# A change to a kernel

A Trainium2 kernel in raw Bass. Each change is traced through the code before it is run; then its result is given, and at the end why.

## The inputs

The reference program's inputs, by name, type and shape:

~~~text
L0_attn_u: float32 [4, 1024, 256]
L0_attn_log_neg_real: float32 [64]
L0_attn_imag: float32 [64]
L0_attn_B_mat: float32 [64, 256]
L0_attn_C_mat: float32 [256, 64]
L0_attn_D: float32 [256]
L0_attn_gamma: float32 [256]
L0_attn_beta: float32 [256]
L0_ffn_gate_w: float32 [64, 256]
L0_ffn_gate_bias: float32 [64]
L0_ffn_eg_w: float32 [64, 128, 256]
L0_ffn_eu_w: float32 [64, 128, 256]
L0_ffn_ed_w: float32 [64, 256, 128]
L0_ffn_sg_w: float32 [256, 256]
L0_ffn_su_w: float32 [256, 256]
L0_ffn_sd_w: float32 [256, 256]
L1_attn_Wq: float32 [256, 1024]
L1_attn_bq: float32 [1024]
L1_attn_Wk: float32 [256, 1024]
L1_attn_bk: float32 [1024]
L1_attn_Wv: float32 [256, 1024]
L1_attn_bv: float32 [1024]
L1_attn_Wo: float32 [1024, 256]
L1_attn_bo: float32 [256]
L1_ffn_w_gate: int32 [768, 256]
L1_ffn_w_up: int32 [768, 256]
L1_ffn_w_down: int32 [256, 768]
~~~

## The kernel

This version passes the check below. Parts that the changes do not touch are left out, as marked.

~~~python
from contextlib import ExitStack
import concourse.bass as bass
from concourse import mybir
ALU = mybir.AluOpType
ACT = mybir.ActivationFunctionType
AX = mybir.AxisListType
F32 = mybir.dt.float32
BF16 = mybir.dt.bfloat16
I32 = mybir.dt.int32
P = 128
BATCH, SEQ, D = 4, 1024, 256
T = BATCH * SEQ
NT = T // P
DC = D // P
NS = 64
E, GROUPS, TOPG, TOPK = 64, 8, 4, 6
EG = E // GROUPS
INTER = 128
NSH = 2
SLOT_BLOCKS = T * TOPK // P + E
SLOTS = SLOT_BLOCKS * P
FILLS, ZERO_ROW = 16, 1024
H, C = 16, 64
HC = H * C
HID = 768
HT = HID // P
EPS = 1e-5
LOG_SEQ = 10
TWO_PI_HI, TWO_PI_MID, TWO_PI_LO = 6.28125, 0.0019350051879882812, 3.019916050561733e-07
ROUND_MAGIC = 12582912.0
INV_TWO_PI = 0.15915494309189535
def view(ap, dims, offset=0):
    return bass.AP(tensor=ap.tensor, offset=ap.offset + offset, ap=[list(ap.ap[0])] + [list(d) for d in dims])
def wait(eng, sem, value):
    if isinstance(value, int) and value <= 0:
        return
    eng.wait_ge(sem, value)
def settle(eng, sem):
    eng.sem_inc(sem, 1)
class Chain:
    def __init__(self, eng, sem):
        self.eng, self.sem, self.n = eng, sem, 0
    def __call__(self, ins):
        self.mark(ins)
        self.join()
    def mark(self, ins):
        self.n += 1
        ins.then_inc(self.sem, 1)
    def join(self):
        self.eng.wait_ge(self.sem, self.n)
class Alloc:
    def __init__(self, nc, ctx, tag):
        self.nc, self.ctx, self.tag = nc, ctx, tag
    def sb(self, name, shape, dt=F32):
        return self.ctx.enter_context(self.nc.sbuf_tensor(f"{self.tag}_{name}", shape, dt))
    def ps(self, name, shape=(P, 512), dt=F32):
        return self.ctx.enter_context(self.nc.psum_tensor(f"{self.tag}_{name}", list(shape), dt))
    def sem(self, name):
        return self.ctx.enter_context(self.nc.semaphore(f"{self.tag}_{name}"))
def tokens(ap):
    return ap.rearrange("(n p) d -> p n d", p=P)
# ... lines 62 to 92 left out
def normalise_and_score(nc, k, io, scratch):
    with ExitStack() as ctx:
# ... lines 95 to 106 left out
        PER = NT // 4
        with nc.Block() as block:
            @block.sync
            def _(sp):
                for q in range(4):
                    sp.dma_start(k.x[:, q * PER:(q + 1) * PER, :],
                                 tokens(io["u"])[:, q * PER:(q + 1) * PER, :]).then_inc(x_in[q], 16)
                sp.dma_start(gate_wT[:], io["gate_wT"].rearrange("(c p) e -> p c e", p=P)).then_inc(w_in, 16)
                sp.dma_start(k.gate_bias[:], io["gate_bias"].partition_broadcast(P)).then_inc(w_in, 16)
                sp.wait_ge(zeroed, 1)
                fill = scratch["slot_x"].rearrange("(q p s) d -> q p (s d)", q=FILLS, p=P)
                for q in range(FILLS):
                    sp.dma_start(fill[q].rearrange("p (r n) -> p r n", n=ZERO_ROW),
                                 view(k.zeros[:], [[0, SLOTS * D // (FILLS * P * ZERO_ROW)], [1, ZERO_ROW]])
                                 ).then_inc(k.slots_filled, 16)
# ... lines 122 to 136 left out
            def _(pool):
                nc.gpsimd.memset(k.zeros[:], 0.0).then_inc(zeroed, 1)
                c = Chain(pool, pool_step)
                pool.wait_ge(moments, NT)
                c(nc.gpsimd.tensor_scalar(rstd[:], mv[:, :, 1], EPS, None, ALU.add))
                nc.gpsimd.tensor_tensor(rstd[:], rstd[:], k.minus_half[:], ALU.pow).then_inc(pow_done, 1)
            @block.tensor
            def _(pe):
                def score(n):
                    pe.wait_ge(evacuated, n + 1)
                    for c in range(DC):
                        ins = nc.tensor.matmul(logits[:, n, :], k.xnT[:, c, n * P:(n + 1) * P], gate_wT[:, c, :],
                                               start=(c == 0), stop=(c == DC - 1), skip_group_check=True)
                    ins.then_inc(logit_done, 1)
# ... lines 151 to 161 left out
            def _(act):
                for n in range(NT):
                    act.wait_ge(turned, n + 1)
                    nc.scalar.copy(k.xnT[:, :, n * P:(n + 1) * P], tr[n % 2][:]).then_inc(evacuated, 1)
                for q in range(4):
                    act.wait_ge(logit_done, NT)
                    nc.scalar.activation(k.score[:, q * 8:(q + 1) * 8, :], logits[:, q * 8:(q + 1) * 8, :],
                                         ACT.Sigmoid).then_inc(score_done, 1)
                act.wait_ge(score_done, 4)
# ... lines 171 to 199 left out
            def _(pool):
                nc.gpsimd.memset(keep[:], 1.0).then_inc(masks, 1)
                nc.gpsimd.memset(keep_t[:], 1.0).then_inc(masks, 1)
                pool.wait_ge(masks, 2)
                nc.gpsimd.memset(view(keep[:], [[E, NT]]), 0.0).then_inc(masks, 1)
                nc.gpsimd.memset(keep_t[:, :, 0], 0.0).then_inc(masks, 1)
# ... lines 206 to 294 left out
def recurrence_and_shared(nc, k, io, scratch):
    with ExitStack() as ctx:
# ... lines 297 to 322 left out
        NW = 11
        HALF = SEQ // 512
        with nc.Block() as block:
            @block.sync
            def _(sp):
                for h in range(2):
                    half = slice(h * NS, (h + 1) * NS)
                    sp.dma_start(vec[half, 0:1], io["log_neg_real"]).then_inc(w_in, 16)
                    sp.dma_start(vec[half, 1:2], io["imag"]).then_inc(w_in, 16)
                    sp.dma_start(cT[half, :], io["cT"]).then_inc(w_in, 16)
                    sp.dma_start(bT[:, :, half], io["bT"].rearrange("(c p) n -> p c n", p=P)).then_inc(w_in, 16)
                for dst, name in ((d1, "D"), (gamma, "gamma"), (beta, "beta")):
                    sp.dma_start(dst[:], io[name].partition_broadcast(P)).then_inc(w_in, 16)
                sp.dma_start(sgT[:], io["sgT"].rearrange("(c p) i -> p c i", p=P)).then_inc(w_in, 16)
                sp.dma_start(suT[:], io["suT"].rearrange("(c p) i -> p c i", p=P)).then_inc(w_in, 16)
                sp.dma_start(sdT[:], io["sdT"].rearrange("(c p) h -> p c h", p=P)).then_inc(w_in, 16)
            W_ALL = 16 * 14
# ... lines 340 to 431 left out
                def shared(q):
                    for i in range(NSH):
                        n = q * NSH + i
                        dve.wait_ge(silu_done, n + 1)
                        wait(dve, sy_done, 4 * (q - 1))
                        v.tensor_tensor(sh[:, q % 2, i, :], sg[:, n % 2, :], ups[:], ALU.mult).then_inc(sh_done, 1)
                def add_shared(n):
                    dve.wait_ge(sy_done, n + 1)
                    dve.wait_ge(pool_step, NT + 1)
                    v.tensor_tensor(k.x[:, n, :], k.x[:, n, :], y[n % 2][:], ALU.add).then_inc(sy_free, 1)
# ... lines 442 to 477 left out
            def _(pe):
                pe.wait_ge(w_in, W_ALL)
                def states_in(b):
                    for h in range(HALF):
                        n = b * HALF + h
                        wait(pe, z_free, n - 1)
                        for c in range(DC):
                            ins = nc.tensor.matmul(z[h][:], bT[:, c, :], k.xnT[:, c, n * 512:(n + 1) * 512],
                                                   start=(c == 0), stop=(c == DC - 1))
                        ins.then_inc(z_done, 1)
# ... lines 488 to 497 left out
                def up(q):
                    for i in range(NSH):
                        n = q * NSH + i
                        wait(pe, sh_done, n)
                        for dst, w in ((ups, suT), (gps, sgT)):
                            for c in range(DC):
                                ins = nc.tensor.matmul(dst[:], w[:, c, i * P:(i + 1) * P],
                                                       k.xnT[:, c, q * 512:(q + 1) * 512],
                                                       start=(c == 0), stop=(c == DC - 1))
                        ins.then_inc(g_done, 1)
                def down(q):
                    pe.wait_ge(sh_done, NSH * (q + 1))
                    for j in range(4):
                        n = 4 * q + j
                        wait(pe, sy_free, n - 1)
                        for i in range(NSH):
                            ins = nc.tensor.matmul(y[n % 2][:], sh[:, q % 2, i, j * P:(j + 1) * P], sdT[:, i, :],
                                                   start=(i == 0), stop=(i == NSH - 1))
                        ins.then_inc(sy_done, 1)
# ... lines 517 to 522 left out
def routed_experts(nc, k, io, scratch):
    RING = 8
    TURNS = SLOT_BLOCKS // RING
    with ExitStack() as ctx:
# ... lines 527 to 541 left out
        pool_settled, sp_settled = a.sem("pool_settled"), a.sem("sp_settled")
        def done(i, j):
            return i * RING + (j + 1)
        def block_loop(eng, blocks):
            blocks(0)
            with eng.Fori(1, TURNS) as i:
                blocks(i)
        with nc.Block() as block:
            @block.gpsimd
            def _(pool):
                def blocks(i):
                    for j in range(RING):
                        b = i * RING + j
                        wait(pool, w_in[j], i * 16)
                        pool.tensor_copy(wi[j][:], k.weight_row[:, bass.ds(b, 1)]).then_inc(idx_ready, 1)
                        pool.wait_ge(idx_ready, done(i, j))
                        wait(pool, y_done, done(i, j) - RING)
                        settle(pool, pool_settled)
                        pool.indirect_dma_start(w[j][:], None, weights,
                                                bass.IndirectOffsetOnAxis(ap=wi[j][:], axis=0)).then_inc(w_in[j], 16)
                block_loop(pool, blocks)
            @block.tensor
            def _(pe):
                def turn(j, i):
                    pe.wait_ge(x_in[j], i * 16 + 16)
                    wait(pe, xT_ready, done(i, j) - 2)
                    for c in range(DC):
                        ins = nc.tensor.transpose(tr[j % 2][:, c, :], xr[j][:, c * P:(c + 1) * P], k.ident[:])
                    ins.then_inc(turned, 1)
                def up(j, i):
                    pe.wait_ge(xT_ready, done(i, j))
                    pe.wait_ge(w_in[j], i * 16 + 16)
                    wait(pe, hid_ready, done(i, j) - 2)
                    for s in range(2):
                        for c in range(DC):
                            ins = nc.tensor.matmul(gu[j % 2][:, s, :], w[j][:, (2 * s + c) * P:(2 * s + c + 1) * P],
                                                   xT[j][:, c, :], start=(c == 0), stop=(c == DC - 1))
                    ins.then_inc(gu_done, 1)
                def down(j, i):
                    pe.wait_ge(hid_ready, done(i, j))
                    wait(pe, y_ready, done(i, j) - 2)
                    nc.tensor.matmul(yp[j % 2][:], hid[j][:], w[j][:, 2 * D:3 * D], start=True,
                                     stop=True).then_inc(y_done, 1)
                def blocks(i):
                    for j in range(RING + 2):
                        if j < RING:
                            turn(j, i)
                        if 1 <= j <= RING:
                            up(j - 1, i)
                        if j >= 2:
                            down(j - 2, i)
                block_loop(pe, blocks)
            @block.scalar
            def _(act):
                def blocks(i):
                    for j in range(RING + 1):
                        if j < RING:
                            act.wait_ge(gu_done, done(i, j))
                            wait(act, hid_ready, done(i, j) - RING)
                            nc.scalar.activation(gate[j][:], gu[j % 2][:, 0, :], ACT.Silu).then_inc(gate_ready, 1)
                        if j >= 1:
                            act.wait_ge(y_done, done(i, j - 1))
                            wait(act, y_out[j - 1], i * 16)
                            nc.scalar.copy(yo[j - 1][:], yp[(j - 1) % 2][:]).then_inc(y_ready, 1)
                block_loop(act, blocks)
            @block.vector
            def _(dve):
                def blocks(i):
                    for j in range(RING + 1):
                        if j < RING:
                            dve.wait_ge(turned, done(i, j))
                            wait(dve, gu_done, done(i, j) - RING)
                            nc.vector.tensor_copy(xT[j][:], tr[j % 2][:]).then_inc(xT_ready, 1)
                        if j >= 1:
                            dve.wait_ge(gate_ready, done(i, j - 1))
                            wait(dve, y_done, done(i, j - 1) - RING)
                            nc.vector.tensor_tensor(hid[j - 1][:], gate[j - 1][:], gu[(j - 1) % 2][:, 1, :],
                                                    ALU.mult).then_inc(hid_ready, 1)
                block_loop(dve, blocks)
            @block.sync
            def _(sp):
                blocks_of = lambda t: scratch[t].rearrange("(b p) d -> p b d", p=P)
                def load(i, j):
                    wait(sp, turned, done(i, j) - RING)
                    settle(sp, sp_settled)
                    sp.dma_start(xr[j][:].unsqueeze(1), blocks_of("slot_x")[:, bass.ds(i * RING + j, 1), :]
                                 ).then_inc(x_in[j], 16)
                def store(i, j):
                    sp.wait_ge(y_ready, done(i, j))
                    settle(sp, sp_settled)
                    sp.dma_start(blocks_of("slot_out")[:, bass.ds(i * RING + j, 1), :], yo[j][:].unsqueeze(1)
                                 ).then_inc(y_out[j], 16)
# ... lines 634 to 643 left out
def combine(nc, k, io, scratch):
    with ExitStack() as ctx:
        a = Alloc(nc, ctx, "cmb")
        RING = 4
# ... lines 648 to 658 left out
            def _(pool):
                for n in range(NT):
                    wait(pool, summed, n - RING + 1)
                    for j in range(TOPK):
                        pool.indirect_dma_start(y[n % RING][:, j, :], None, scratch["slot_out"],
                                                bass.IndirectOffsetOnAxis(ap=k.slot[:, n, j:j + 1], axis=0)
                                                ).then_inc(y_in[n % RING], 16)
                c = Chain(pool, pool_step)
                pool.wait_ge(moments, NT)
                c(nc.gpsimd.tensor_scalar(rstd[:], mv[:, :, 1], EPS, None, ALU.add))
                nc.gpsimd.tensor_tensor(rstd[:], rstd[:], k.minus_half[:], ALU.pow).then_inc(pow_done, 1)
# ... lines 670 to 697 left out
            def _(pe):
                for n in range(NT):
                    pe.wait_ge(xn_done, n + 1)
                    wait(pe, evacuated, n - 1)
                    for c in range(DC):
                        ins = nc.tensor.transpose(tr[n % 2][:, c, :], k.xn[:, n, c * P:(c + 1) * P], k.ident[:])
                    ins.then_inc(turned, 1)
            @block.scalar
            def _(act):
                for n in range(NT):
                    act.wait_ge(turned, n + 1)
                    wait(act, xT_out[n % RING], 16 * (n // RING))
                    nc.scalar.copy(xT[:, n % RING], tr[n % 2][:]).then_inc(evacuated, 1)
# ... lines 711 to 726 left out
HU = H // 2
BLK = 16
NB = C // BLK
FRAME, FRAME_W = (C + 1) * HU, (BLK + 4) * HU
QL = (C + 4) * HU
HALF = C * HU
def plan_chunks():
    out = []
    for a, rows in ((0, 2), (1, 2), (2, 4), (3, 4)):
        for r in range(0, BLK, rows):
            out.append((a, r, rows, C - a * BLK - r))
    return out
CHUNKS = plan_chunks()
NCH = len(CHUNKS)
FIRST = [CHUNKS.index(next(x for x in CHUNKS if x[0] == a)) for a in range(NB)]
def before_in(order, c):
    a, r, rows, n = CHUNKS[c]
    at = order.index(a)
    if at:
        back, held = 0, order[at - 1]
    else:
        back, held = NCH, order[-1]
    step = CHUNKS[FIRST[held]][2]
    return FIRST[held] + (r + rows - 1) // step - back
S_BEFORE = [before_in((3,) if CHUNKS[c][0] == 3 else (0, 1, 2), c) for c in range(NCH)]
PV_BEFORE = [before_in((0, 1, 2, 3), c) for c in range(NCH)]
NPROJ = 6
NUP = HT // 2
NWORK = NPROJ + NUP
LAG = 3
def attention_and_ffn(nc, k, io, scratch):
    with ExitStack() as ctx:
# ... lines 759 to 763 left out
        wgT, wuT, wdT = a.sb("wgT", [P, DC, HID]), a.sb("wuT", [P, DC, HID]), a.sb("wdT", [P, HT, D])
        s_all = a.sb("s", [P, BLK * FRAME + BLK * FRAME_W])
        pv_all = a.sb("pv", [P, BLK * FRAME])
        q = [a.sb(f"q{i}", [P, 2, QL]) for i in range(2)]
        m = [a.sb(f"m{i}", [P, 2, QL]) for i in range(2)]
# ... lines 769 to 777 left out
        out_sb = a.sb("out_sb", [P, D])
        num, den = [a.ps(f"num{i}") for i in range(2)], [a.ps(f"den{i}") for i in range(2)]
        kp, vp = a.ps("kp"), a.ps("vp")
        work, misc = a.ps("work"), a.ps("misc")
        w_in, dequant, x2_in, y_out, padded = (a.sem(s) for s in ("w_in", "dequant", "x2_in", "y_out", "padded"))
        xT_in = [a.sem(f"xT_in{u}") for u in range(2)]
        work_done, work_out, scanned, max_step, kp_ready, vp_ready, mult_done, sub_done, exp_done, pv_done = (
            a.sem(s) for s in ("work_done", "work_out", "scanned", "max_step", "kp", "vp", "mult", "sub", "exp", "pv"))
        num_done, den_done, log_done, inv_ready, newton = (
            a.sem(s) for s in ("num_done", "den_done", "log_done", "inv_ready", "newton"))
        split = a.sem("split")
        silu_done, hid_done, acc_done, y_ready, settled = (
            a.sem(s) for s in ("silu", "hid", "acc", "y_ready", "settled"))
        stage = [s_all[:, i * DC * HID:(i + 1) * DC * HID].bitcast(I32) for i in range(3)]
        rest = s_all[:, 3 * DC * HID:3 * DC * HID + 3 * HC]
        with nc.Block() as block:
            @block.sync
            def _(sp):
                for i, name in enumerate(("WqT", "WkT", "WvT")):
                    sp.dma_start(wqkv[i][:], io[name].rearrange("(c p) n -> p c n", p=P)).then_inc(w_in, 16)
                for i, name in enumerate(("bq", "bk", "bv")):
                    sp.dma_start(rest[:, i * HC:(i + 1) * HC], io[name].partition_broadcast(P)).then_inc(w_in, 16)
                sp.dma_start(wo[:], io["Wo"].rearrange("(c p) n -> p c n", p=P)).then_inc(w_in, 16)
                for i, (name, c) in enumerate((("wgT", DC), ("wuT", DC), ("wdT", HT))):
                    sp.dma_start(stage[i].rearrange("p (c n) -> p c n", c=c),
                                 io[name].rearrange("(c p) n -> p c n", p=P)).then_inc(w_in, 16)
            @block.gpsimd
            def _(pool):
                for t in (q[0], q[1], m[0], m[1]):
                    nc.gpsimd.memset(t[:], 0.0).then_inc(padded, 1)
                nc.gpsimd.memset(pv_all[:], 0.0).then_inc(padded, 1)
                pool.wait_ge(padded, 5)
            @block.vector
            def _(dve):
                dve.wait_ge(w_in, 160)
                v = nc.vector
                for i, w in enumerate((wgT, wuT, wdT)):
                    v.tensor_scalar(w[:].rearrange("p c n -> p (c n)"), stage[i], 1.0 / 127.0, None,
                                    ALU.mult).then_inc(dequant, 1)
                parts = bias[:].rearrange("p w n -> p (w n)")
                c = Chain(dve, split)
                c.mark(v.memset(keep_max[:], 0.0))
                c.mark(v.memset(keep_min[:], 0.0))
                c.mark(v.memset(part_rows[:], 0.0))
                c(v.tensor_copy(parts, rest))
                c.mark(v.memset(keep_max[:, :, 0], -3.0e38))
                c.mark(v.memset(keep_min[:, :, 0], 3.0e38))
                for row in (0, 64, 96):
                    c.mark(v.memset(part_rows[row:row + 1, :], 1.0))
                c(v.tensor_tensor(rest, rest, parts, ALU.subtract))
                c(v.tensor_copy(parts[64:128, :], rest[64:128, :]))
                c(v.tensor_tensor(rest[64:128, :], rest[64:128, :], parts[64:128, :], ALU.subtract))
                c(v.tensor_copy(parts[96:128, :], rest[96:128, :]))
                dve.wait_ge(dequant, 3)
                c(v.memset(s_all[:], 0.0))
        def unit_loop(eng, unit):
            for t in range(2):
                for h in range(2):
                    unit(t, t, h)
            with eng.Fori(1, NT // 2) as i:
                for u in range(2):
                    for h in range(2):
                        unit(i * 2 + u, u, h)
        def first(t):
            return isinstance(t, int) and t == 0
        def count(t, h, c):
            return t * (2 * NCH) + (h * NCH + c + 1)
        def work_use(t, at):
            if isinstance(t, int) and t < 0:
                return at + 1
            return t * NWORK + (NPROJ + at + 1)
        def s_row(x):
            return (x % BLK) * FRAME if x < 3 * BLK else BLK * FRAME + (x % BLK) * FRAME_W
        def s_part(c):
            a, r, rows, n = CHUNKS[c]
            width = FRAME if a < 3 else FRAME_W
            return view(s_all[:], [[width + HU, rows], [1, n * HU]], s_row(a * BLK + r) + r * HU)
        def pv_part(c):
            a, r, rows, n = CHUNKS[c]
            return view(pv_all[:], [[FRAME + HU, rows], [1, n * HU]], r * FRAME + r * HU)
        def by_query(x, h, c):
            a, r, rows, n = CHUNKS[c]
            return view(x, [[HU, rows], [1, n * HU]], h * QL + (a * BLK + r) * HU)
        def by_key(x, c):
            a, r, rows, n = CHUNKS[c]
            return view(x, [[0, rows], [1, n * HU]])
        PE_WORK = {0: {0: (0,), 4: (1,)}, 1: {0: (2,), 3: (3,), 6: (4,), 9: (5,), 12: (6,), 15: (7,), 18: (8,)}}
        ACT_WORK = {0: {3: (0,), 7: (1,)}, 1: {3: (2,), 6: (3,), 9: (4,), 12: (5,), 15: (6,), 18: (7,), 21: (8,)}}
        PE_DOWN = 12
        DVE_SCAN, DVE_MAX, DVE_DIVIDE, DVE_OUT = {6: 0, 9: 1}, 20, 7, 20
        POOL_MAX, POOL_HID = 12, 4
        ACT_V, ACT_SUMS, ACT_K = 1, 4, 21
        with nc.Block() as block:
            @block.sync
            def _(sp):
                def load(t, u):
                    if not isinstance(t, int) or t >= 2:
                        sp.wait_ge(work_done, work_use(t - 2, NWORK - 1))
                        settle(sp, settled)
                    sp.dma_start(xT[u][:].rearrange("p c t -> p (c t)"),
                                 scratch["xT"][bass.ds(t, 1)].rearrange("o p n -> (o p) n")).then_inc(xT_in[u], 16)
                def finish(t):
                    wait(sp, y_ready, t)
                    settle(sp, settled)
                    sp.dma_start(x2[:], tokens(scratch["x2"])[:, bass.ds(t, 1), :].rearrange("p o d -> p (o d)")
                                 ).then_inc(x2_in, 16)
                    sp.wait_ge(y_ready, t + 1)
                    settle(sp, settled)
                    sp.dma_start(tokens(io["out"])[:, bass.ds(t, 1), :].rearrange("p o d -> p (o d)"), out_sb[:]
                                 ).then_inc(y_out, 16)
                def unit(t, u, h):
                    if h == 0:
                        load(t + 1, 1 - u)
                        if not first(t):
                            finish(t - 1)
                load(0, 0)
                unit_loop(sp, unit)
                finish(NT - 1)
                sp.wait_ge(y_out, 16 * NT)
            @block.gpsimd
            def _(pool):
                def maxima(t, u):
                    pool.wait_ge(scanned, t * 4 + 4)
                    turned = [[HALF, 2], [1, C], [C, HU]]
                    nc.gpsimd.tensor_tensor(view(m[u][:], [[QL, 2], [HU, C], [1, HU]]), view(k_top[:], turned),
                                            view(q[u][:], [[QL, 2], [HU, C], [1, HU]]), ALU.mult).then_inc(max_step, 1)
                    nc.gpsimd.tensor_tensor(view(low_q[:], [[HALF, 2], [HU, C], [1, HU]]), view(k_low[:], turned),
                                            view(q[u][:], [[QL, 2], [HU, C], [1, HU]]), ALU.mult).then_inc(max_step, 1)
                def gated(t):
                    pool.wait_ge(silu_done, t + 1)
                    nc.gpsimd.tensor_tensor(hid[:], hid[:], gu_sb[:, :, 1], ALU.mult).then_inc(hid_done, 1)
                def unit(t, u, h):
                    if h == 0:
                        pool.wait_ge(max_step, t * 3 + 3)
                    for c in range(NCH):
                        pool.wait_ge(mult_done, count(t, h, c))
                        nc.gpsimd.tensor_tensor(s_part(c), s_part(c), by_query(m[u][:], h, c), ALU.subtract
                                                ).then_inc(sub_done, 1)
                        if c == POOL_HID and h == 0 and not first(t):
                            gated(t - 1)
                        if c == POOL_MAX and h == 1:
                            maxima(t + 1, 1 - u)
                maxima(0, 0)
                unit_loop(pool, unit)
                gated(NT - 1)
            @block.scalar
            def _(act):
                def copy_k(t, h):
                    act.wait_ge(work_out, work_use(t - 1, 3))
                    wait(act, mult_done, count(t, h, -1))
                    nc.scalar.copy(kp[:], kk[:, h, :]).then_inc(kp_ready, 1)
                def copy_v(t, h):
                    act.wait_ge(work_out, work_use(t - 1, 5))
                    wait(act, pv_done, count(t, h, -1))
                    nc.scalar.copy(vp[:], vv[:, h, :]).then_inc(vp_ready, 1)
                def reciprocal(t, h):
                    n = t * 2 + h
                    act.wait_ge(den_done, count(t, h, NCH - 1))
                    wait(act, newton, n * 3)
                    nc.scalar.activation(log_den[:], den[h][:], ACT.Ln).then_inc(log_done, 1)
                    act.wait_ge(log_done, n + 1)
                    nc.scalar.activation(inv[:], log_den[:], ACT.Exp, scale=-1.0).then_inc(inv_ready, 1)
                def evacuate(t, u, at):
                    n = work_use(t - 1, at)
                    act.wait_ge(work_done, n)
                    half = at % 2
                    if at < 2:
                        wait(act, mult_done, count(t - 1, 0, -1))
                        nc.scalar.copy(q[u][:, half, 0:HALF], work[:]).then_inc(work_out, 1)
                    elif at < 4:
                        wait(act, kp_ready, t * 2)
                        wait(act, max_step, t * 3)
                        nc.scalar.copy(view(k_low[:], [[C, HU], [1, C]], half * HALF),
                                       view(work[:], [[1, HU], [HU, C]]))
                        nc.scalar.copy(kk[:, half, :], work[:]).then_inc(work_out, 1)
                    else:
                        wait(act, vp_ready, t * 2)
                        nc.scalar.copy(vv[:, half, :], work[:]).then_inc(work_out, 1)
                def keep_up(t, r):
                    act.wait_ge(work_done, work_use(t, NPROJ + r))
                    wait(act, hid_done, t)
                    nc.scalar.copy(gu_sb[:, r].rearrange("p s h t -> p (s h t)"), work[:]).then_inc(work_out, 1)
                def unit(t, u, h):
                    before = (t, 0) if h else (t - 1, 1)
                    for c in range(NCH):
                        act.wait_ge(sub_done, count(t, h, c))
                        nc.scalar.activation(s_part(c), s_part(c), ACT.Exp, scale=C ** -0.5).then_inc(exp_done, 1)
                        if c == ACT_V:
                            copy_v(t, h)
                        if c == ACT_K:
                            copy_k(*((t, 1) if h == 0 else (t + 1, 0)))
                        if c == ACT_SUMS and not (first(t) and h == 0):
                            reciprocal(*before)
                        for at in ACT_WORK[h].get(c, ()):
                            if at < NPROJ:
                                evacuate(t + 1, 1 - u, at)
                            else:
                                keep_up(t, at - NPROJ)
                    if h == 1:
                        act.wait_ge(work_out, work_use(t, NWORK - 1))
                        wait(act, acc_done, t)
                        nc.scalar.activation(hid[:], gu_sb[:, :, 0], ACT.Silu).then_inc(silu_done, 1)
                for at in range(NPROJ):
                    evacuate(0, 0, at)
                copy_k(0, 0)
                unit_loop(act, unit)
                reciprocal(NT - 1, 1)
            @block.vector
            def _(dve):
                v = nc.vector
                def products(t, u, h, c):
                    dve.wait_ge(kp_ready, t * 2 + h + 1)
                    wait(dve, den_done, count(t, h, S_BEFORE[c]))
                    v.tensor_tensor(s_part(c), by_query(q[u][:], h, c), by_key(kp[:], c), ALU.mult
                                    ).then_inc(mult_done, 1)
                def times_v(t, h, c):
                    dve.wait_ge(exp_done, count(t, h, c))
                    dve.wait_ge(vp_ready, t * 2 + h + 1)
                    wait(dve, num_done, count(t, h, PV_BEFORE[c]))
                    v.tensor_tensor(pv_part(c), s_part(c), by_key(vp[:], c), ALU.mult).then_inc(pv_done, 1)
                def scans(t, half):
                    flat = lambda x: x[:].rearrange("p h c -> p (h c)")
                    wait(dve, max_step, t * 3)
                    dve.wait_ge(work_out, work_use(t - 1, 2 + half))
                    v.tensor_tensor_scan(k_top[:, half, :], flat(keep_max), k_low[:, half, :], 0.0, ALU.add, ALU.max
                                         ).then_inc(scanned, 1)
                    dve.wait_ge(scanned, t * 4 + (2 * half + 1))
                    v.tensor_tensor_scan(k_low[:, half, :], flat(keep_min), k_low[:, half, :], 0.0, ALU.add, ALU.min
                                         ).then_inc(scanned, 1)
                def larger(t, u):
                    dve.wait_ge(max_step, t * 3 + 2)
                    v.tensor_tensor(m[u][:, :, 0:HALF], m[u][:, :, 0:HALF], low_q[:], ALU.max).then_inc(max_step, 1)
                def divide(t, h):
                    n = t * 6 + 3 * h
                    dve.wait_ge(inv_ready, t * 2 + h + 1)
                    v.tensor_tensor(den[h][:], den[h][:], inv[:], ALU.mult).then_inc(newton, 1)
                    dve.wait_ge(newton, n + 1)
                    v.scalar_tensor_tensor(out=inv2[:], in0=den[h][:], scalar=2.0, in1=inv[:],
                                           op0=ALU.subtract, op1=ALU.mult).then_inc(newton, 1)
                    dve.wait_ge(newton, n + 2)
                    if h == 0:
                        wait(dve, acc_done, t)
                    v.scalar_tensor_tensor(out=attnT[:, NB * h:NB * h + NB, :].rearrange("p c t -> p (c t)"),
                                           in0=num[h][:], scalar=-1.0, in1=inv2[:], op0=ALU.mult, op1=ALU.mult
                                           ).then_inc(newton, 1)
                def output(t):
                    dve.wait_ge(acc_done, t + 1)
                    dve.wait_ge(x2_in, 16 * (t + 1))
                    wait(dve, y_out, 16 * t)
                    v.tensor_tensor(out_sb[:], misc[:, 0:D], x2[:], ALU.add).then_inc(y_ready, 1)
                def unit(t, u, h):
                    before = (t, 0) if h else (t - 1, 1)
                    started = not (first(t) and h == 0)
                    for s in range(NCH):
                        products(t, u, h, s)
                        if s >= LAG:
                            times_v(t, h, s - LAG)
                        elif started:
                            times_v(*before, NCH + s - LAG)
                        if s in DVE_SCAN and h == 1:
                            scans(t + 1, DVE_SCAN[s])
                        if s == DVE_MAX and h == 1:
                            larger(t + 1, 1 - u)
                        if s == DVE_DIVIDE and started:
                            divide(*before)
                        if s == DVE_OUT and h == 0 and not first(t):
                            output(t - 1)
                scans(0, 0)
                scans(0, 1)
                larger(0, 0)
                unit_loop(dve, unit)
                for c in range(NCH - LAG, NCH):
                    times_v(NT - 1, 1, c)
                divide(NT - 1, 1)
                output(NT - 1)
            @block.tensor
            def _(pe):
                def project(t, u, at):
                    pe.wait_ge(xT_in[u], 8 * (t - u) + 16)
                    wait(pe, work_out, work_use(t - 1, at - 1))
                    which, half = at // 2, at % 2
                    for c in range(DC):
                        nc.tensor.matmul(work[:], xT[u][:, c, :], wqkv[which][:, c, half * 512:half * 512 + 512],
                                         start=(c == 0), stop=False)
                    nc.tensor.matmul(work[:], part_rows[:], bias[:, which, half * 512:half * 512 + 512],
                                     start=False, stop=True).then_inc(work_done, 1)
                def up(t, u, r):
                    pe.wait_ge(work_out, work_use(t, NPROJ + r - 1))
                    for s, w in enumerate((wgT, wuT)):
                        for h in range(2):
                            tile = 2 * r + h
                            for c in range(DC):
                                ins = nc.tensor.matmul(work[:, (2 * s + h) * P:(2 * s + h + 1) * P],
                                                       w[:, c, tile * P:(tile + 1) * P], xT[u][:, c, :],
                                                       start=(c == 0), stop=(c == DC - 1))
                    ins.then_inc(work_done, 1)
                def sums(t, h, c):
                    pe.wait_ge(pv_done, count(t, h, c))
                    a, r0, rows, n = CHUNKS[c]
                    for dst, buf, done in ((num[h], pv_all, num_done), (den[h], s_all, den_done)):
                        for x in range(a * BLK + r0, a * BLK + r0 + rows):
                            row = (x % BLK) * FRAME if buf is pv_all else s_row(x)
                            for b in range(a, NB):
                                ins = nc.tensor.matmul(dst[:, b * P:(b + 1) * P],
                                                       buf[:, row + (b - a) * P:row + (b - a + 1) * P], k.ident[:],
                                                       start=(x == 0 and b == 0), stop=False, is_transpose=True,
                                                       skip_group_check=True)
                        ins.then_inc(done, 1)
                def down(t):
                    pe.wait_ge(newton, t * 6 + 6)
                    pe.wait_ge(hid_done, t + 1)
                    wait(pe, y_ready, t)
                    for c in range(HC // P):
                        nc.tensor.matmul(misc[:, 0:D], attnT[:, c, :], wo[:, c, :], start=(c == 0), stop=False)
                    for i in range(HT):
                        ins = nc.tensor.matmul(misc[:, 0:D], hid[:, i // 2, i % 2, :], wdT[:, i, :], start=False,
                                               stop=(i == HT - 1))
                    ins.then_inc(acc_done, 1)
                def unit(t, u, h):
                    for c in range(NCH):
                        if c == 0:
                            wait(pe, newton, t * 6 + (3 * h - 3))
                        sums(t, h, c)
                        for at in PE_WORK[h].get(c, ()):
                            if at < NPROJ:
                                project(t + 1, 1 - u, at)
                            else:
                                up(t, u, at - NPROJ)
                        if c == PE_DOWN and h == 0 and not first(t):
                            down(t - 1)
                for at in range(NPROJ):
                    project(0, 0, at)
                unit_loop(pe, unit)
                down(NT - 1)
class Shared:
    pass
def build(nc, io, scratch):
    k = Shared()
    with ExitStack() as outer:
        a = Alloc(nc, outer, "k")
        make_constants(nc, a, k)
        with ExitStack() as early:
            b = Alloc(nc, early, "e")
            k.x, k.xn = b.sb("x", [P, NT, D]), b.sb("xn", [P, NT, D])
            k.slot = b.sb("slot", [P, NT, 8], I32)
            k.choice_w = b.sb("choice_w", [P, TOPK, NT])
            k.weight_row = b.sb("weight_row", [P, SLOT_BLOCKS], I32)
            k.slots_filled = b.sem("slots_filled")
            with ExitStack() as turned:
                c = Alloc(nc, turned, "t")
                k.zeros = c.sb("zeros", [P, ZERO_ROW])
                k.xnT = c.sb("xnT", [P, DC, T])
                k.score, k.gate_bias = c.sb("score", [P, NT, E]), c.sb("gate_bias", [P, E])
                normalise_and_score(nc, k, io, scratch)
                route(nc, k, io, scratch)
                recurrence_and_shared(nc, k, io, scratch)
            routed_experts(nc, k, io, scratch)
            combine(nc, k, io, scratch)
        attention_and_ffn(nc, k, io, scratch)
def kernel(**inputs):
    import numpy as np
    import concourse.bacc as bacc
    from concourse.bass_utils import run_bass_kernel_spmd
    g = {n: np.asarray(v) for n, v in inputs.items()}
    f0, f1, s0, a1 = "L0_ffn_", "L1_ffn_", "L0_attn_", "L1_attn_"
    def halves(w):
        return w.reshape(E, INTER, DC, P).transpose(0, 3, 2, 1).reshape(E * P, DC * INTER)
    def by_channel(w):
        return w.reshape(-1, 2, H // 2, C).transpose(0, 1, 3, 2).reshape(w.shape)
    arrays = {
        "u": g[s0 + "u"].reshape(T, D),
        "log_neg_real": g[s0 + "log_neg_real"].reshape(NS, 1), "imag": g[s0 + "imag"].reshape(NS, 1),
        "bT": g[s0 + "B_mat"].T, "cT": g[s0 + "C_mat"].T,
        "D": g[s0 + "D"], "gamma": g[s0 + "gamma"], "beta": g[s0 + "beta"],
        "gate_wT": g[f0 + "gate_w"].T, "gate_bias": g[f0 + "gate_bias"],
        "experts": np.concatenate([halves(g[f0 + "eg_w"]), halves(g[f0 + "eu_w"]),
                                   g[f0 + "ed_w"].transpose(0, 2, 1).reshape(E * P, D)], axis=1),
        "sgT": g[f0 + "sg_w"].T, "suT": g[f0 + "su_w"].T, "sdT": g[f0 + "sd_w"].T,
        "WqT": by_channel(g[a1 + "Wq"]), "WkT": by_channel(g[a1 + "Wk"]), "WvT": by_channel(g[a1 + "Wv"]),
        "Wo": by_channel(g[a1 + "Wo"].T).T,
        "bq": by_channel(g[a1 + "bq"]), "bk": by_channel(g[a1 + "bk"]), "bv": by_channel(g[a1 + "bv"]),
        "bo": g[a1 + "bo"],
        "wgT": g[f1 + "w_gate"].T, "wuT": g[f1 + "w_up"].T, "wdT": g[f1 + "w_down"].T,
    }
    arrays = {n: np.ascontiguousarray(v) for n, v in arrays.items()}
    nc = bacc.Bacc("TRN2", target_bir_lowering=False, num_devices=1)
    io = {n: nc.dram_tensor(n, v.shape, mybir.dt.from_np(v.dtype), kind="ExternalInput").ap()
          for n, v in arrays.items()}
    io["out"] = nc.dram_tensor("out", (T, D), F32, kind="ExternalOutput").ap()
    scratch = {n: nc.dram_tensor(n, shape, F32).ap() for n, shape in (
        ("slot_x", (SLOTS, D)), ("slot_out", (SLOTS, D)), ("x2", (T, D)),
        ("xT", (NT + 1, P, D)))}
    build(nc, io, scratch)
    r = run_bass_kernel_spmd(nc, [arrays], core_ids=[0])
    return r.results[0]["out"].reshape(BATCH, SEQ, D)
~~~

## The check

Each version is built for the chip and then run in the instruction-level simulator with its race detector on. The run must end, and the outputs must be finite and agree with the reference within bounds. A version can fail by a data race, a semaphore race, a deadlock, NaN or inf, wrong values, a read of memory that it has not written, or a refusal by the build. The simulator fills memory that was never written with NaN and refuses most reads of bytes that still belong to an earlier tile. The race detector takes semaphore waits and drains, with what follows from them, as order. Queue order serves between TensorE's matmuls and transposes, except in the row-tile case below; on another engine it does not order a compute instruction's write after an earlier compute instruction's read, whatever the distance. It also counts as data races, when nothing orders them, two engines on one PSUM bank and 32-partition quadrant, reads included; two matmuls from different row tiles of one tiling mode into one bank and quadrant; and two Pool instructions in which different Q7 cores both read or both write the same 16 partitions, the cores being counted from each operand's start partition. A wait on an engine's compute instruction covers its earlier compute instructions. Most reads of SBUF or PSUM bytes last written under another tensor's name are refused, padding included.

## Change 1, to the kernel above

~~~diff
--- before.py
+++ after.py
@@ -988,6 +988,7 @@
                 def products(t, u, h, c):
                     dve.wait_ge(kp_ready, t * 2 + h + 1)
                     wait(dve, den_done, count(t, h, S_BEFORE[c]))
+                    wait(dve, pv_done, count(t, h, S_BEFORE[c]))
                     v.tensor_tensor(s_part(c), by_query(q[u][:], h, c), by_key(kp[:], c), ALU.mult
                                     ).then_inc(mult_done, 1)
                 def times_v(t, h, c):
@@ -1072,9 +1073,10 @@
                                                        start=(c == 0), stop=(c == DC - 1))
                     ins.then_inc(work_done, 1)
                 def sums(t, h, c):
-                    pe.wait_ge(pv_done, count(t, h, c))
                     a, r0, rows, n = CHUNKS[c]
-                    for dst, buf, done in ((num[h], pv_all, num_done), (den[h], s_all, den_done)):
+                    for dst, buf, ready, done in ((den[h], s_all, exp_done, den_done),
+                                                  (num[h], pv_all, pv_done, num_done)):
+                        pe.wait_ge(ready, count(t, h, c))
                         for x in range(a * BLK + r0, a * BLK + r0 + rows):
                             row = (x % BLK) * FRAME if buf is pv_all else s_row(x)
                             for b in range(a, NB):
~~~

### Trace

1. Inventory, in diff order.
- `products`: adds `wait(dve, pv_done, count(t, h, S_BEFORE[c]))` before the DVE write of `s_part(c)`.
- `sums`: removes the leading `pe.wait_ge(pv_done, ...)`.
- The tuple order is swapped. `den[h]` from `s_all` comes first behind `exp_done`, and `num[h]` from `pv_all` comes second behind `pv_done`. `den_done` now fires before the `num` transposes of the same chunk. No shape, bank or allocation changes.

2. Schedule constants. CHUNKS has 8+8+4+4 entries, so NCH=24 and FIRST=[0,8,16,20]. S_BEFORE is -8 for c=0, -5 for c=7, 0 for c=8, 7 for c=15, 9 for c=16, 15 for c=19, and -4..-1 for c=20..23. PV_BEFORE is -4 for c=0, -2 for c=4, -1 for c=6.

3. Can the new `pv_done` wait in `products` block DVE on its own future work? At s=0 it needs chunk 16 of the previous unit, and chunks up to 20 are issued. At s=8 it needs chunk 0, with 4 issued. At s=16 it needs 9, with 12 issued. At s=19 it needs chunk 15, and s=18 issued `times_v` of 18-3=15, so it is just met. At s=20..23 it needs the previous unit's last chunks, issued by s=2. In the first unit the negative counts are skipped by `value <= 0`. No cycle arises here.

4. Is overwriting `s_part` still ordered? Its readers are the PE den transposes (`den_done` wait), DVE `times_v` (new `pv_done` wait) and the in-place Pool subtraction and ACT exponential, which the first two both follow. That wait replaces what `den_done` used to imply.

5. Is the den read of `s_all` ready? ACT's `activation(s_part(c), ...)` increments `exp_done`, and PE waits for `count(t, h, c)`. `times_v` only reads the same bytes, so the overlap is read with read in SBUF. The num read waits on `pv_done`. `pv_all` reuse waits on `num_done`, still incremented once per chunk. PE's new order needs only exp(c) before den(c), which is no later than pv(c), so no deadlock appears.

6. Who used `den_done` to cover num? `reciprocal` waits `den_done` for chunk 23, then ACT increments `inv_ready`; `divide` waits `inv_ready` and then reads `in0=num[h][:]`. Before the change, num(23) preceded den(23) on PE, so that wait covered it. Now num(23) follows. Does another wait cover it?

7. Middle trip, h=0: `divide(t-1, 1)` runs at s=7. DVE's own `num_done` wait from `times_v(4)` reaches only -2, chunk 22, so it is not enough. On ACT, however, `ACT_WORK[0][3]` runs `evacuate(t+1, 1-u, 0)` before `ACT_SUMS` = 4. It waits `work_done` >= 9t+7, the projection PE issues after `sums(t, 0, 0)`, hence after num(23) of unit (t-1,1). A wait on a compute instruction covers the engine's earlier compute instructions, so `inv_ready` carries that order.

8. Middle trip, h=1: `divide(t, 0)`. `ACT_WORK[1][3]` evacuates at=2, which waits for the projection PE issues after `sums(t, 1, 0)`. That follows num(23) of (t,0). Covered too, the first units included: t=0, h=1 has work_use(0,2)=9, the third projection after the initial six.

9. Last trip: after the loops ACT runs `reciprocal(NT - 1, 1)` directly. Its latest `work_done` wait belongs to PE work at c=18 of unit (31,1), before `sums(31,1,23)`. It then waits `den_done` = 31*48+48 = 1536, which now fires before the last num transposes.

10. DVE's tail: `times_v` for c=21,22,23 waits `num_done` at PV_BEFORE, where c=23 gives 16+15//4=19. Then `divide(31, 1)` waits `inv_ready` 64, `newton` 190 and 191, and reads `num[1]`. PE's num pass for chunk 23 waits `pv_done` 1536, which only puts it after `times_v(23)`. It then writes four transposes (x=60..63, b=3) into columns 384..511 of `num[1]`. No wait puts those writes before the DVE read; `newton` is DVE's own and `inv_ready` derives from den only.

11. This is a missing true dependency, and also PE writing and DVE reading one PSUM bank and quadrant. The Trainium skill's PSUM page says such a pair is not arbitrated and must be guarded with a semaphore per bank and quadrant. Both operands remain legal, and `output(31)` waits on `acc_done`, too late to help.

12. Other banks: `den[h]` reuse still follows `wait(pe, newton, ...)` at c=0, before both passes. `vp` reuse waits `pv_done` directly. Both close.

13. Weighing: every in-loop divide is protected by the evacuation waits at c=3, while the final divide has none. Timing may well deliver right values, since two ACT and two DVE operations intervene, but the detector counts waits. The forecast is a data race on `num[1]` in the closing `divide`.

Verdict before the run: it fails with a data race (chance of passing: 7 in 100).

### Result

The version failed with a data race.

~~~text
PsumBankConflict: PSUM bank conflict (core 0): DVE READ(at_num1) and the earlier PE WRITE(at_num1) both use PSUM bank 1, partitions 0-31, and nothing orders them: the earlier instruction is PE instruction #24445 and engine DVE is only synchronized with PE instructions through #24441.
Prior Instruction I-11862 :  PE Matmult out=[dt.float32@at_num1_set+384:[[512, 128], [1, 128]]] in=[dt.float32@k_ident_set:[[128, 128], [1, 128]], dt.float32@at_pv_set+7800:[[8320, 128], [1, 128]]] start_tensor_calc=False stop_tensor_calc=False is_transpose=True tile_size=(128, 128) tile_position=(0, 0)  update:S[at_num_done]++1
Current Instruction I-8328 : DVE TensorScalarPtr wait:S[at_newton]>=191 out=[dt.float32@at_attnT_set+512:[[1024, 128], [1, 512]]] in=[dt.float32@at_num1_set:[[512, 128], [1, 512]], -1, dt.float32@at_inv2_set:[[512, 128], [1, 512]]] op0=AluOpType.mult reverse0=False op1=AluOpType.mult reverse1=False apply_transpose=False is_tensor_scalar_addr=False is_scalar_tensor_tensor=True is_tensor_tensor_scan=False negate_second_output=False  update:S[at_newton]++1
~~~

## Trying a fix

Step 10 found it: DVE I-8328 is the closing `divide`'s read of `num1`, with `newton` at 191. PE #24445 ends the four `num` transposes of chunk 23, while DVE is ordered only through #24441, where `den_done` fires.

~~~diff
--- before.py
+++ after.py
@@ -1019,4 +1019,5 @@
                     if h == 0:
                         wait(dve, acc_done, t)
+                    dve.wait_ge(num_done, count(t, h, NCH - 1))
                     v.scalar_tensor_tensor(out=attnT[:, NB * h:NB * h + NB, :].rearrange("p c t -> p (c t)"),
                                            in0=num[h][:], scalar=-1.0, in1=inv2[:], op0=ALU.mult, op1=ALU.mult
~~~

`num_done` rises once per chunk, so `count(t, h, NCH - 1)`, 1536 in the closing call, covers the last four transposes before DVE reads `num[h]`. A deadlock is the new risk: chunk 23's `num` pass needs `pv_done`, but its `times_v` is issued by s=2 of the next unit, before `divide` at s=7, and before the closing `divide` too. Later writes to `num[h]` still wait for `newton`. A pass is likely. Chance of passing: 94 in 100.

The patched version passed the check.

The pass confirms that the `num_done` wait closes the race and brings no deadlock; the patched version was not run on a chip. The patch cures the fault, since DVE now waits for the producer of what it reads. It keeps the swapped order and the split waits. Inside the loop, ACT's `work_done` waits already ordered the same pair, so only the closing `divide` needed it. The code shows no other place to mend.

## Why change 1 failed

The rule is in the message and in the Trainium skill's PSUM page: two engines on one bank and quadrant need an order.

In the passing kernel num came before den on PE, so the `den_done` wait in `reciprocal` covered both for `divide`. After the swap it leaves out the num transposes of chunk 23.

On a chip the code is exposed too: nothing there orders the write before the read, and the PSUM page gives an error and wrong data for a collision. The intervening ACT and DVE work may hide it by timing; that was not run.

The trace in hindsight. Steps 9 and 10 decided the case, and both hold: the final `reciprocal` has no later `work_done` wait, and nothing else puts num chunk 23 before the read of `num[1]`.

The message names the tail, which agrees with steps 7 and 8, where the in-loop divides are found covered. The patched version keeps the new `pv_done` wait and the swapped order and passes, which settles in the simulator the deadlock and reuse doubts of steps 3 to 5 and 12. No deciding step rested on left-out lines.

To carry over. When two producers that share a loop on one engine are swapped, list every consumer that waited only on the later one's semaphore, and check the code after the loop separately, where waits from neighbouring work may no longer cover the gap.
